# A change to a kernel

A Trainium2 kernel in raw Bass. Each change is traced through the code before it is run; then its result is given, and at the end why.

## The inputs

From the reference program:

~~~python
kernel_name = 'mk_flamingo_gated_d4_seqx_r8_c6f1cf'
~~~

The reference program's inputs, by name, type and shape:

~~~text
x: float32 [4, 256, 128]
ctx_1024: float32 [4, 256, 128]
mask_BxSxS2_bk0: bool [4, 256, 256]
g_xattn: float32 [4]
g_ffn: float32 [4]
L0_xattn_Wq: float32 [128, 128]
L0_xattn_Wk: float32 [128, 128]
L0_xattn_Wv: float32 [128, 128]
L0_xattn_Wo: float32 [128, 128]
L0_ffn_W_Q: float32 [128, 128]
L0_ffn_W_K: float32 [128, 128]
L0_ffn_W_O: float32 [128, 128]
L0_ffn_W_inv: float32 [128, 128]
L0_ffn_V_fwd: float32 [8, 128, 64]
L0_ffn_W_fwd: float32 [8, 128, 64]
L0_ffn_U_fwd: float32 [8, 128, 64]
L0_ffn_b_fwd: float32 [8, 128]
L0_ffn_V_inv: float32 [8, 128, 64]
L0_ffn_W_inv_exp: float32 [8, 128, 64]
L0_ffn_U_inv: float32 [8, 128, 64]
L0_ffn_b_inv: float32 [8, 128]
L0_ffn_router_w1: float32 [128, 128]
L0_ffn_router_b1: float32 [128]
L0_ffn_router_w2: float32 [8, 128]
L0_ffn_router_b2: float32 [8]
L0_ffn_alpha_bi: float32 []
L0_ffn_expert_bias: float32 [8]
L1_xattn_Wq: float32 [1024, 128]
L1_xattn_Wkv: float32 [2048, 128]
L1_xattn_Wo: float32 [128, 1024]
L1_xattn_nbias: float32 [1]
L1_ffn_centroids: float32 [8, 128]
L1_ffn_gamma: float32 [8, 128]
L1_ffn_beta: float32 [8, 128]
L1_ffn_W1: float32 [8, 512, 128]
L1_ffn_b1: float32 [8, 512]
L1_ffn_W2: float32 [8, 128, 512]
L1_ffn_b2: float32 [8, 128]
L2_ffn_kernel: float32 [128, 128]
L2_ffn_bias: float32 [128]
L2_ffn_a: float32 [128, 16]
L2_ffn_b: float32 [16, 128]
L3_xattn_ln_l_w: float32 [128]
L3_xattn_ln_l_b: float32 [128]
L3_xattn_ln_c_w: float32 [128]
L3_xattn_ln_c_b: float32 [128]
L3_xattn_Wq: float32 [128, 1024]
L3_xattn_Wkv: float32 [128, 2048]
L3_xattn_Wo: float32 [1024, 128]
L3_xattn_bo: float32 [128]
L3_ffn_gate_w: float32 [8, 128]
L3_ffn_gate_k: float32 [8, 128, 512]
L3_ffn_up_k: float32 [8, 128, 512]
L3_ffn_down_k: float32 [8, 512, 128]
L3_ffn_sh_gate: float32 [128, 256]
L3_ffn_sh_up: float32 [128, 256]
L3_ffn_sh_down: float32 [256, 128]
~~~

## The kernel

This version passes the check below. Parts that the changes do not touch are left out, as marked.

~~~python
from contextlib import ExitStack
import numpy as np
import concourse.bass as bass
from concourse import mybir
F32 = mybir.dt.float32
F32R = mybir.dt.float32r
U8 = mybir.dt.uint8
ALU = mybir.AluOpType
ACT = mybir.ActivationFunctionType
AX = mybir.AxisListType
P = 128
B, S, D = 4, 256, 128
T = B * S
NT = T // P
# ... lines 15 to 32 left out
for _name, _width in (
    ("ident", P), ("spread", 2 * P), ("lo_q", 1), ("lo_k", 1), ("one_rows", 1), ("head", GH),
# ... lines 35 to 77 left out
def build(nc, x, ctx_tok, ctx_t, mask, small, wa0, wf0, wb1, wf1, wa2, wb3, wf3, out):
    stack = ExitStack()
    with stack:
# ... lines 81 to 85 left out
        res = sb("residual", [P, NT, D])
        xn = sb("normed_tokens", [P, NT, D])
# ... lines 88 to 104 left out
        raw_a = sb("raw_a", [P, E * W_F1])
# ... lines 106 to 126 left out
        ld = {n: sem("loaded_" + n) for n in ("x", "ctx_t", "ctx_tok", "small", "mask", "a0", "f0", "b1", "f1", "a2", "b3", "f3")}
# ... lines 128 to 132 left out
        s_ve = sem("ln_variance_ready")
# ... lines 134 to 149 left out
        def norm_dve_tokens(dve, order, n, src, dst, meanwhile=None):
            if src is xn:
                dve.wait_ge(s_xn, NT * n)
            for t in range(NT):
                order.done(nc.vector.bn_stats(stats[:, t, :], src[:, t, :]))
            order.wait()
            for t in range(NT):
                order.done(nc.vector.bn_aggr(mv[:, t, :], stats[:, t, :]))
            order.wait()
            nc.vector.tensor_scalar(ve[:, :], mv[:, :, 1], EPS, None, ALU.add).then_inc(s_ve, 1)
            dve.wait_ge(s_ve, n + 1)
            if meanwhile is not None:
                meanwhile()
            dve.wait_ge(s_pow, n + 1)
            order.step(nc.vector.tensor_tensor(rt[:, :], rs[:, :], rs[:, :], ALU.mult))
            order.step(nc.vector.tensor_tensor(rt[:, :], rt[:, :], ve[:, :], ALU.mult))
            order.step(nc.vector.tensor_scalar(rt[:, :], rt[:, :], -0.5, 1.5, ALU.mult, ALU.add))
            order.step(nc.vector.tensor_tensor(rs[:, :], rs[:, :], rt[:, :], ALU.mult))
            for t in range(NT):
                nc.vector.tensor_scalar(dst[:, t, :], src[:, t, :], mv[:, t, 0:1], rs[:, t:t + 1],
                                        ALU.subtract, ALU.mult).then_inc(s_xn, 1)
# ... lines 171 to 173 left out
        def norm_pe(pe, n, m, src=xn):
# ... lines 175 to 190 left out
        def norm_dve_split(dve, order, m, hi, lo, from_bank=True):
# ... lines 192 to 209 left out
        def back_dve(dve, order, r, n, signal=None):
            for h in range(2):
                dve.wait_ge(s_rt, 2 * r + h + 1)
                t = res[:, 4 * h:4 * h + 4, :].rearrange("p t d -> p (t d)")
# ... lines 214 to 332 left out
        def small_act(act, c):
            if c == 0:
                act.wait_ge(s_va, 1)
            else:
                act.wait_ge(ld["ctx_tok"], 16)
# ... lines 338 to 383 left out
        def small_dve(dve, order, c, raw, r0, before_last=None):
# ... lines 385 to 493 left out
        def wide_pe(pe, c, m, raw, r0):
# ... lines 495 to 517 left out
                for h in range(2):
                    for kb in range(2):
                        keys = slice(b * S + kb * P, b * S + (kb + 1) * P)
                        last = mm3(ps[:, 2 * (g % 2) + h, kb * S:(kb + 1) * S], [t[:, keys] for t in w_k[h]],
                                   [t[:, b * S:(b + 1) * S] for t in w_q])
                last.then_inc(W["s"].sem, 1)
            def values(i, g):
                b, p = g % 4, g // 4
                at(i, "p", g + 1)
                if g == 0:
                    at(i, "va", 4)
                elif g % 2 == 0:
                    at(i, "pvc", g // 2)
                for kb in range(2):
                    for h in range(2):
                        last = nc.tensor.matmul(ps[DH * h:DH * (h + 1), 4, (b % 2) * S:(b % 2 + 1) * S],
                                                w_v[:, 2 * b + kb, (2 * p + h) * DH:(2 * p + h + 1) * DH],
                                                w_p[g % 3][:, (2 * h + kb) * S:(2 * h + kb + 1) * S],
                                                start=kb == 0, stop=kb == 1)
                last.then_inc(W["pv"].sem, 1)
            def denominators(i, k):
                if k:
                    at(i, "at", k)
                at(i, "ps", 2 * k + 2)
                for h in range(2):
                    for b in range(2):
                        r = BLK * (2 * h + b)
                        last = nc.tensor.matmul(ps[r:r + BLK, 5, 0:S], w_ones, w_ps[b][:, h * S:(h + 1) * S],
                                                start=True, stop=True)
                last.then_inc(W["dn"].sem, 1)
            def spread(i, k):
                at(i, "rec", k + 1)
                for b in range(2):
                    last = nc.tensor.matmul(ps[:, 5, b * S:(b + 1) * S], col("spread", b * P, P), w_rec,
                                            start=True, stop=True)
                last.then_inc(W["rb"].sem, 1)
            def output(i, k):
                at(i, "at", k + 1)
                wo = raw[:, bass.ds(i * W_B + (r0 + 3 * QW + (k // 2) * P), P)]
                for t in range(4):
                    last = nc.tensor.matmul(ps[:, 6, t * P:(t + 1) * P], w_at[:, t * P:(t + 1) * P], wo,
                                            start=True, stop=True)
                last.then_inc(W["o"].sem, 1)
            def body(i, ahead):
                for g in range(8):
                    k = g // 2
                    values(i, g)
                    if g + 2 < 8 or ahead:
                        scores(i, g + 2)
                    if g % 2 == 0:
                        if k >= 1:
                            spread(i, k - 1)
                        if k < 2 or ahead:
                            at(i, "acc", (0, 0, 1, 2)[k])
                            if k == 0:
                                at(i, "va", 4)
                            if k == 1:
                                at(i, "el", 7)
                            project(i, k + 2)
                        if g == 6 and ahead:
                            at(i, "el", 16)
                            value_tiles(4)
                    else:
                        denominators(i, k)
                        if k == 3 and ahead:
                            at(i, "el", 18)
                            value_tiles(5)
                        if k == 1:
                            at(i, "el", 10)
                        elif k == 2:
                            at(i, "acc", 1)
                            if ahead:
                                at(i, "el", 13)
                        elif k == 3:
                            at(i, "acc", 2)
                            if ahead:
                                at(i, "va", 5)
                        if k >= 1:
                            output(i, k - 1)
# ... lines 597 to 606 stand in the diff
            project(0, 0)
            for n in range(4):
                if n < 2:
                    at(0, "el", (1, 3)[n])
                else:
                    at(0, "va", n - 1)
                value_tiles(n)
            at(0, "va", 4)
            project(0, 1)
            pe.wait_ge(s_winit, c + 1)
            scores(0, 0)
            scores(0, 1)
            at(0, "el", 6)
            wide_passes(pe, body)
        def wide_act(act, c, func, bias):
            def at(i, name, k):
                act.wait_ge(W[name].sem, W[name].at(c, i, k))
            def high(i, k):
                h = k % 2
                if k >= 2:
                    at(i, "s", 2 * k - 2)
                at(i, "qk", 2 * k + 1)
                nc.scalar.activation(half(w_q[0], h), bank(6), ACT.Copy).then_inc(W["eh"].sem, 1)
                at(i, "qk", 2 * k + 2)
                for j in range(2):
                    rows = slice(DH * j, DH * (j + 1))
                    nc.scalar.activation(half(w_k[j][0], h)[rows, :], ps[rows, 7, :], ACT.Copy)\
                        .then_inc(W["eh"].sem, 1)
            def sums(i, k):
                at(i, "pv", 2 * k + 2)
                if k:
                    at(i, "at", k)
                nc.scalar.activation(w_pv, bank(4), ACT.Copy).then_inc(W["pvc"].sem, 1)
            def value_tiles(i, n):
                if n >= 4:
                    at(i, "pv", 6 if n < 6 else 8)
                at(i, "vp", n + 1)
                m = n % 4
                nc.scalar.activation(w_v[:, 2 * m:2 * m + 2, :].rearrange("p t c -> p (t c)"),
                                     bank(6 + n % 2), ACT.Copy).then_inc(W["va"].sem, 1)
            def weights(i, g):
                at(i, "y", g + 1)
                p = w_p[g % 8 % 3]
                nc.scalar.activation(p, p, func, bias=bias, scale=0.125).then_inc(W["p"].sem, 1)
            def body(i, ahead):
                high(i, 2)
                for g in range(2, 8):
                    k = g // 2
                    weights(i, g)
                    if g % 2 == 0:
                        sums(i, k - 1)
                    elif k < 2 or ahead:
                        high(i, k + 2)
                if ahead:
                    value_tiles(i, 4)
                sums(i, 3)
                if ahead:
                    weights(i, 8)
                    value_tiles(i, 5)
                    weights(i, 9)
                    value_tiles(i, 6)
                    value_tiles(i, 7)
            high(0, 0)
            for n in range(4):
                value_tiles(0, n)
            high(0, 1)
            weights(0, 0)
            weights(0, 1)
            wide_passes(act, body)
        def wide_pool_init(pool, c, n):
            pool.wait_ge(s_pow, n + 1)
            for j in range(2):
                rows = slice(DH * (1 - j), DH * (2 - j))
                for t in w_k[j]:
                    nc.gpsimd.memset(t[rows, :].bitcast(F32), 0.0).then_inc(s_wcl, 1)
                pool.wait_ge(s_wcl, 4 * c + 2 * (j + 1))
            nc.gpsimd.memset(w_ones, 1.0).then_inc(s_winit, 1)
            pool.wait_ge(s_winit, c + 1)
        def wide_pool(pool, c):
# ... lines 686 to 692 left out
            def body(i, ahead):
                for g in range(2, 10 if ahead else 8):
# ... lines 695 to 705 left out
        def wide_dve(dve, order, c, raw, r0):
# ... lines 707 to 743 left out
            def add(i, k):
# ... lines 745 to 747 left out
                r = xn[:, 4 * h:4 * h + 4, :].rearrange("p t d -> p (t d)")
                nc.vector.tensor_tensor(r, r, bank(6), ALU.add).then_inc(W["acc"].sem, 1)
            def body(i, ahead):
                for k in range(4):
                    if k < 3 or ahead:
# ... lines 753 to 755 left out
                    if k < 2 or ahead:
                        low(i, k + 2)
                    if k < 3 or ahead:
                        bound(i, 2 * k + 3)
                    if k == 1 and ahead:
# ... lines 761 to 777 left out
        def tokens_in(dve, order, n, src):
            for h in range(2):
                r = res[:, 4 * h:4 * h + 4, :].rearrange("p t d -> p (t d)")
# ... lines 781 to 793 left out
        def split_stack(order, w, at, last=False):
# ... lines 795 to 924 left out
        def f0_dve(dve, order):
# ... lines 926 to 949 left out
            dve.wait_ge(ld["f0"], 16)
# ... lines 951 to 957 left out
                    at("u", 0)
                    base = i * (2 * W_F0) + (RF0 + br * W_F0)
                    vw = raw_a[:, bass.ds(base, 2 * P)]
                    nc.vector.tensor_copy(f_vw[br][0], vw).then_inc(F["w"].sem, 1)
                    nc.vector.tensor_copy(f_u[br], raw_a[:, bass.ds(base + 2 * P, P)]).then_inc(F["w"].sem, 1)
                    nc.vector.tensor_copy(f_sel[br], raw_a[:, bass.ds(base + 3 * P, P)]).then_inc(F["w"].sem, 1)
                    at("w", 4 * br + 1)
                    nc.vector.tensor_tensor(f_vw[br][1], vw, f_vw[br][0].bitcast(F32), ALU.subtract)\
                        .then_inc(F["w"].sem, 1)
                def weigh(n):
                    h = n % 2
                    at("xs", n + 1)
                    at("yw", n + 1)
                    order.step(nc.vector.tensor_tensor(f_z[h], f_xs[h], bank(2 + h), ALU.mult))
                    at("u", max(0, n - 1))
                    nc.vector.tensor_tensor(f_zz[h], f_z[h], bank(4 + h), ALU.mult).then_inc(F["z"].sem, 1)
                def add(n):
                    h = n % 2
                    at("u", n + 1)
                    at("acc", max(0, n - 1))
                    nc.vector.tensor_tensor(half(out_t, h), half(out_t, h), bank(6 + h), ALU.add)\
                        .then_inc(F["acc"].sem, 1)
                weights(0)
                weights(1)
                weigh(0)
                weigh(1)
                for n in range(4):
                    add(n)
                    if n + 2 < 4:
                        weigh(n + 2)
            order.end(NKT)
            dve.wait_ge(F["acc"].sem, F["acc"].at(0, NKT, 0))
            dve.wait_ge(s_fb, 1)
            nc.vector.tensor_tensor(out_t[:, :], out_t[:, :], bank(6, 2), ALU.add).then_inc(s_fo, 1)
        G = signals("f1", E // 2, w=10, up=16, a=16, al=16, dn=16, cb=2, cc=2, t=4, acc=4)
        s_gb = sem("f1_bias_product")
        g_w = [(wr[:, 2048 * s:2048 * s + 1024], wr[:, 2048 * s + 1024:2048 * s + 2048]) for s in range(2)]
        g_a = [(wr[:, 4096 + 1024 * k:4608 + 1024 * k], wr[:, 4608 + 1024 * k:5120 + 1024 * k]) for k in range(4)]
        g_wt = wr[:, 8192:9216]
        g_sel = [wr[:, 9216 + 128 * k:9344 + 128 * k] for k in range(2)]
        g_af = [wf[:, 4096 + 512 * k:4608 + 512 * k] for k in range(4)]
        g_cw = wf[:, 1024:2048]
        g_t = [wf[:, 2048 + 512 * k:2560 + 512 * k] for k in range(2)]
        g_shift = wf[:, 3072:3072 + E * NF]
        g_b1 = [wf[:, 3104 + NF * k:3104 + NF * (k + 1)] for k in range(2)]
        PASSES = E // 2
        def passes(eng, body):
            with eng.Fori(0, PASSES - 1) as i:
                body(i, False)
            body(PASSES - 1, True)
        def f1_shifts_pe(pe):
            pe.wait_ge(ld["f1"], 16)
            for e in range(E):
                for f in range(NF):
                    last = nc.tensor.matmul(ps[:, 4, e * NF + f:e * NF + f + 1],
                                            raw_a[:, e * W_F1 + f * P:e * W_F1 + (f + 1) * P], col("beta", e, 1),
                                            start=True, stop=True)
            last.then_inc(s_gb, 1)
        def f1_pe(pe, m):
            pe.wait_ge(s_xf, 2 * m + 2)
            logits_pe(xf, col("centroids"), 5)
            def up(i, n):
                s, h, f = n // 8, n // 4 % 2, n % 4
                if n % 8 == 0:
                    pe.wait_ge(G["w"].sem, G["w"].at(0, i, 5 * s + 5))
                pe.wait_ge(G["a"].sem, G["a"].at(0, i, max(0, n - 2)))
                mm3(ps[:, (0, 1, 2, 7)[n % 4], :], [v[:, f * P:(f + 1) * P] for v in g_w[s % 2]],
                    (half(xh, h), half(xl, h))).then_inc(G["up"].sem, 1)
            def body(i, last_pass):
                def at(name, k):
                    pe.wait_ge(G[name].sem, G[name].at(0, i, k))
                def down(n):
                    s, h, f = n // 8, n // 4 % 2, n % 4
                    at("al", n + 1)
                    if f == 0:
                        at("t", max(0, 2 * (s - 1) + h + 1) if s else 0)
                    last = mm3(bank(3 + h), [v[:, 512 + f * P:512 + (f + 1) * P] for v in g_w[s]], g_a[n % 4],
                               start=f == 0, stop=f == NF - 1)
                    last.then_inc(G["dn"].sem, 1)
# ... lines 1037 to 1043 stand in the diff
                            last = nc.tensor.matmul(bank(5 + h), g_sel[s], half(g_wt, h), start=True, stop=True)
                        last.then_inc(G["cb"].sem, 1)
                    down(n)
            pe.wait_ge(s_xs, 2 * splits(m) + 2)
            up(0, 0)
            up(0, 1)
            stack_pe(pe, 1)
            pe.wait_ge(s_wt, 2)
            passes(pe, body)
            pe.wait_ge(G["acc"].sem, G["acc"].at(0, PASSES, 0))
            back_pe(pe)
        def f1_act(act):
            softmax_act(act, 2, scale=-1.0)
            stack_act(act, 1, g_wt)
            def body(i, last_pass):
                def at(name, k):
                    act.wait_ge(G[name].sem, G[name].at(0, i, k))
                for n in range(16):
                    s, f = n // 8, n % 4
                    at("up", n + 1)
                    at("al", max(0, n - 3))
                    at("dn", max(0, n - 3))
# ... lines 1066 to 1072 stand in the diff
            passes(act, body)
        def f1_pool(pool):
            def body(i, last_pass):
                for n in range(4):
                    h = n % 2
                    pool.wait_ge(G["t"].sem, G["t"].at(0, i, n + 1))
                    pool.wait_ge(G["acc"].sem, G["acc"].at(0, i, max(0, n - 1)))
                    nc.gpsimd.tensor_tensor(half(out_t, h), half(out_t, h), g_t[h], ALU.add).then_inc(G["acc"].sem, 1)
            passes(pool, body)
        def f1_piece(dve, i, s, k):
            def expert(base, n):
                return sm[:, bass.ds(i * (2 * n) + (s * n + SMALL[base][0]), n)]
            w1 = raw_a[:, bass.ds(i * (2 * W_F1) + s * W_F1, 512)]
            w2 = raw_a[:, bass.ds(i * (2 * W_F1) + (s * W_F1 + 512), 512)]
            (hi, lo), gam = g_w[s], expert("gamma", 1)
            if k == 0:
                ins = nc.vector.tensor_scalar(hi[:, 0:512], w1, gam, None, ALU.mult)
            elif k == 1:
                ins = nc.vector.tensor_copy(hi[:, 512:1024], w2)
            elif k == 2:
                dve.wait_ge(G["w"].sem, G["w"].at(0, i, 5 * s + 1))
                ins = nc.vector.scalar_tensor_tensor(out=lo[:, 0:512], in0=w1, scalar=gam,
                                                     in1=hi[:, 0:512].bitcast(F32), op0=ALU.mult, op1=ALU.subtract)
            elif k == 3:
                dve.wait_ge(G["w"].sem, G["w"].at(0, i, 5 * s + 2))
                ins = nc.vector.tensor_tensor(lo[:, 512:1024], w2, hi[:, 512:1024].bitcast(F32), ALU.subtract)
            else:
# ... lines 1100 to 1110 stand in the diff
            pick_max(order, oh, lg, t1, mcol)
            nc.vector.tensor_copy(lg, mcol.unsqueeze(2).to_broadcast((P, NT, E))).then_inc(s_lx, 1)
            dve.wait_ge(s_le, 3)
            order.step(nc.vector.tensor_scalar(ex, ex, 1.0, None, ALU.add))
            order.step(nc.vector.reciprocal(ex, ex))
            order.step(nc.vector.tensor_tensor(ex, ex, oh, ALU.mult))
            dve.wait_ge(s_clear, 2)
            split_stack(order, ex, 0, True)
            def body(i, last_pass):
                def at(name, k):
                    dve.wait_ge(G[name].sem, G[name].at(0, i, k))
                for n in range(16):
                    s, h, f = n // 8, n // 4 % 2, n % 4
                    at("a", n + 1)
                    at("dn", max(0, n - 3))
                    nc.vector.tensor_tensor(g_a[n % 4][1], g_af[n % 4], g_a[n % 4][0].bitcast(F32), ALU.subtract)\
                        .then_inc(G["al"].sem, 1)
                    if n % 8 == 1 or (n % 8 == 5):
                        q = (n - 5) // 4
                        if n > 1:
                            weigh(dve, i, q)
                    if 2 <= n % 8 <= 6 and not (s == 1 and last_pass):
                        k = n % 8 - 2
                        if k == 0:
                            at("dn", 8 * s)
                            at("cb", s)
                        if s == 0:
                            f1_piece(dve, i, 1, k)
                        else:
                            f1_piece(dve, i + 1, 0, k)
                weigh(dve, i, 3)
            def weigh(dve, i, q):
                s, h = q // 2, q % 2
                dve.wait_ge(G["dn"].sem, G["dn"].at(0, i, 4 * q + 4))
                dve.wait_ge(G["cc"].sem, G["cc"].at(0, i, s + 1))
                dve.wait_ge(G["acc"].sem, G["acc"].at(0, i, max(0, q - 1)))
                b2 = sm[:, bass.ds(i * 2 + (s + SMALL["b2"][0]), 1)]
                nc.vector.scalar_tensor_tensor(out=g_t[h], in0=bank(3 + h), scalar=b2, in1=half(g_cw, h),
                                               op0=ALU.add, op1=ALU.mult).then_inc(G["t"].sem, 1)
            passes(dve, body)
        q_s = [sb(f"quant_{n}", [P, 1]) for n in ("max", "all", "scale", "inverse")]
        q_w = sb("quant_weights", [P, D])
        s_qm, s_qa, s_ql, s_qw = [sem("quant_" + n) for n in ("row_max", "all_max", "low_rank", "ready")]
        def quant_pool(pool):
            pool.wait_ge(s_qm, 1)
            nc.gpsimd.partition_all_reduce(q_s[1][:, :], q_s[0][:, :], P, bass.bass_isa.ReduceOp.max).then_inc(s_qa, 1)
        def quant_pe(pe):
            nc.tensor.matmul(ps[:, 4, 0:D], col("lora_a"), col("lora_b"), start=True, stop=True).then_inc(s_ql, 1)
        def quant_dve_max(dve):
            nc.vector.tensor_reduce(q_s[0][:, :], col("quant_w"), AX.X, ALU.max, apply_absolute_value=True).then_inc(s_qm, 1)
        def quant_dve(dve, order):
            dve.wait_ge(s_qa, 1)
            dve.wait_ge(s_ql, 1)
            scale, inv, w = q_s[2][:, :], q_s[3][:, :], q_w[:, :]
            order.step(nc.vector.tensor_scalar(scale, q_s[1][:, :], 1.0 / 7.0, None, ALU.mult))
            order.step(nc.vector.reciprocal(inv, scale))
            order.step(nc.vector.tensor_scalar(w, col("quant_w"), inv, None, ALU.mult))
            order.step(nc.vector.tensor_scalar(w, w, ROUND, None, ALU.add))
            order.step(nc.vector.tensor_scalar(w, w, -ROUND, 7.0, ALU.add, ALU.min))
            order.step(nc.vector.tensor_scalar(w, w, -8.0, scale, ALU.max, ALU.mult))
            nc.vector.tensor_tensor(w, w, ps[:, 4, 0:D], ALU.add).then_inc(s_qw, 1)
        K = signals("f3", E // 2, w=10, gu=16, sg=16, a=16, ah=16, al=16, dn=16, cb=2, cc=2, t=4, acc=4)
        s_kw = sem("f3_shared_weights")
        k_w = [(wr[:, 3072 * s:3072 * s + 1536], wr[:, 3072 * s + 1536:3072 * s + 3072]) for s in range(2)]
        k_a = [(wr[:, 6144 + 512 * k:6656 + 512 * k], wr[:, 7168 + 512 * k:7680 + 512 * k]) for k in range(2)]
        k_wt = wr[:, 8192:9216]
        k_sel = [wr[:, 9216 + 128 * k:9344 + 128 * k] for k in range(2)]
        k_sg = [wf[:, 512 * k:512 * (k + 1)] for k in range(2)]
        k_af = [wf[:, 1024 + 512 * k:1536 + 512 * k] for k in range(2)]
        k_cw = wf[:, 2048:3072]
        k_t = [wf[:, 3072 + 512 * k:3584 + 512 * k] for k in range(2)]
        FULL = [(s, h, f, NF) for s in range(2) for h in range(2) for f in range(NF)]
        SHARED = [(0, h, f, 2) for h in range(2) for f in range(2)]
        def f3_pe(pe, m):
            pe.wait_ge(s_xf, 2 * m + 2)
            logits_pe(xf, col("gate_w"), 5)
            pe.wait_ge(s_xs, 2 * splits(m) + 2)
            def up(i, n, shared=False):
                s, h, f, nf = (SHARED if shared else FULL)[n % 16]
                if h == 0 and f == 0:
                    if shared:
                        pe.wait_ge(s_kw, 2)
                    else:
                        pe.wait_ge(K["w"].sem, K["w"].at(0, i, 5 * (n // 8) + 5))
                pe.wait_ge(K["a"].sem, K["a"].at(0, i, max(0, n - 1)))
                for k in range(2):
                    c0 = (k * nf + f) * P
                    last = mm3(bank(2 * k + n % 2), [v[:, c0:c0 + P] for v in k_w[s]], (half(xh, h), half(xl, h)))
                last.then_inc(K["gu"].sem, 1)
            def body(i, last_pass, shared):
                steps = SHARED if shared else FULL
                def at(name, k):
                    pe.wait_ge(K[name].sem, K[name].at(0, i, k))
                def down(n):
                    s, h, f, nf = steps[n]
                    at("al", n + 1)
                    if f == 0:
                        at("t", 2 * (s - 1) + h + 1 if s else 0)
                    c0 = (2 * nf + f) * P
                    mm3(bank(4 + h), [v[:, c0:c0 + P] for v in k_w[s]], k_a[n % 2], start=f == 0, stop=f == nf - 1)\
                        .then_inc(K["dn"].sem, 1)
                for n in range(len(steps)):
                    if n + 2 < len(steps) or not shared:
                        up(i, n + 2, shared or (last_pass and n + 2 >= 16))
                    if n % 8 == 3 and not shared:
                        s = n // 8
                        at("cc", s)
                        for h in range(2):
                            last = nc.tensor.matmul(bank(6 + h), k_sel[s], half(k_wt, h), start=True, stop=True)
                        last.then_inc(K["cb"].sem, 1)
                    down(n)
            up(0, 0)
            up(0, 1)
            stack_pe(pe, 2)
            pe.wait_ge(s_wt, 3)
            with pe.Fori(0, PASSES - 1) as i:
                body(i, False, False)
            body(PASSES - 1, True, False)
            body(PASSES, True, True)
            pe.wait_ge(K["acc"].sem, K["acc"].at(0, PASSES, 2))
            back_pe(pe)
        def f3_act(act):
            softmax_act(act, 3)
            stack_act(act, 2, k_wt)
            def body(i, shared):
                steps = SHARED if shared else FULL
                def at(name, k):
                    act.wait_ge(K[name].sem, K[name].at(0, i, k))
                def high(n):
                    at("a", n + 1)
                    at("dn", max(0, n - 1))
                    nc.scalar.activation(k_a[n % 2][0], k_af[n % 2], ACT.Copy).then_inc(K["ah"].sem, 1)
                for n in range(len(steps)):
                    at("gu", n + 1)
                    at("a", max(0, n - 1))
# ... lines 1246 to 1252 stand in the diff
                        nc.scalar.activation(k_cw, bank(6, 2), ACT.Copy).then_inc(K["cc"].sem, 1)
                high(len(steps) - 1)
            with act.Fori(0, PASSES - 1) as i:
                body(i, False)
            body(PASSES - 1, False)
            body(PASSES, True)
        def f3_pool(pool):
            def body(i, count):
                for n in range(count):
                    h = n % 2
                    pool.wait_ge(K["t"].sem, K["t"].at(0, i, n + 1))
                    pool.wait_ge(K["acc"].sem, K["acc"].at(0, i, max(0, n - 1)))
                    nc.gpsimd.tensor_tensor(half(out_t, h), half(out_t, h), k_t[h], ALU.add).then_inc(K["acc"].sem, 1)
            with pool.Fori(0, PASSES) as i:
                body(i, 4)
            body(PASSES, 2)
        def f3_piece(dve, i, s, k):
            w = raw_b[:, bass.ds(i * (2 * W_F3) + s * W_F3, W_F3)]
            hi, lo = k_w[s]
            c = slice(768 * (k % 2), 768 * (k % 2 + 1))
            if k < 2:
                ins = nc.vector.tensor_copy(hi[:, c], w[:, c])
            elif k < 4:
                dve.wait_ge(K["w"].sem, K["w"].at(0, i, 5 * s + k - 1))
                ins = nc.vector.tensor_tensor(lo[:, c], w[:, c], hi[:, c].bitcast(F32), ALU.subtract)
            else:
                ins = nc.vector.tensor_copy(k_sel[s], sm[:, bass.ds(i * (2 * P) + (s * P + SMALL["sel_e"][0]), P)])
            ins.then_inc(K["w"].sem, 1)
        def f3_first(dve):
            dve.wait_ge(ld["f3"], 16)
            for k in range(5):
                f3_piece(dve, 0, 0, k)
        def f3_dve(dve, order):
            dve.wait_ge(s_lg, 4)
            order.step(nc.vector.tensor_copy(lg, ps[:, 5, 0:NT * E].rearrange("p (t e) -> p t e", t=NT)))
            softmax_dve(dve, order, 3)
            pick_max(order, oh, ex, t1, mcol)
            order.step(nc.vector.scalar_tensor_tensor(out=lg.rearrange("p t e -> p (t e)"), in0=oh.rearrange("p t e -> p (t e)"),
                                                      scalar=-2.0, in1=ex.rearrange("p t e -> p (t e)"),
                                                      op0=ALU.mult, op1=ALU.add))
            pick_max(order, oh2, lg, t1, mcol)
            order.step(nc.vector.tensor_tensor(oh, oh, oh2, ALU.add))
            order.step(nc.vector.tensor_tensor(ex, ex, oh, ALU.mult))
            dve.wait_ge(s_clear, 3)
            split_stack(order, ex, 0, True)
            def body(i, last_pass, shared):
                steps = SHARED if shared else FULL
                def at(name, k):
                    dve.wait_ge(K[name].sem, K[name].at(0, i, k))
                def low(n):
                    at("ah", n + 1)
                    at("dn", max(0, n - 1))
                    nc.vector.tensor_tensor(k_a[n % 2][1], k_af[n % 2], k_a[n % 2][0].bitcast(F32), ALU.subtract)\
                        .then_inc(K["al"].sem, 1)
                def weigh(q):
                    h = q % 2
                    at("dn", (2 if shared else 4) * (q + 1))
                    at("acc", max(0, q - 1))
                    if shared:
                        ins = nc.vector.tensor_copy(k_t[h], bank(4 + h))
                    else:
                        at("cc", q // 2 + 1)
                        ins = nc.vector.tensor_tensor(k_t[h], bank(4 + h), half(k_cw, h), ALU.mult)
                    ins.then_inc(K["t"].sem, 1)
                for n in range(len(steps)):
                    at("sg", n + 1)
                    at("al", max(0, n - 1))
                    at("ah", max(0, n - 1))
                    nc.vector.tensor_tensor(k_af[n % 2], k_sg[n % 2], bank(2 + n % 2), ALU.mult).then_inc(K["a"].sem, 1)
                    if n >= 1:
                        low(n - 1)
                    if not shared:
                        s = n // 8
                        if n % 4 == 2 and n > 2:
                            weigh((n - 6) // 4)
                        if 2 <= n % 8 <= 6:
                            k = n % 8 - 2
                            if k == 0:
                                at("dn", 8 * s)
# ... lines 1332 to 1348 left out
                weigh(1 if shared else 3)
# ... lines 1350 to 1353 left out
        def split_ctx(dve, order):
            dve.wait_ge(ld["ctx_t"], 16)
            order.step(nc.vector.tensor_copy(ch[:, :], out_t[:, :]))
            nc.vector.tensor_tensor(cl[:, :], out_t[:, :], ch[:, :].bitcast(F32), ALU.subtract).then_inc(s_ctx, 1)
        def mask_cap(dve, order):
            dve.wait_ge(ld["mask"], 16)
# ... lines 1360 to 1365 left out
        def _(sp):
            def load(dst, src, name):
                sp.dma_start(dst, src).then_inc(ld[name], 16)
            load(res[:, :, :], x, "x")
# ... lines 1370 to 1378 left out
            sp.wait_ge(F["w"].sem, F["w"].at(0, NKT, 0))
            load(raw_a[:, :], wf1, "f1")
            sp.wait_ge(G["w"].sem, G["w"].at(0, PASSES, 0))
            load(raw_a[:, RB3:RB3 + NQ * W_B], wb3, "b3")
            sp.wait_ge(W["acc"].sem, W["acc"].at(0, NQ, 0))
            sp.wait_ge(A["w"].sem, A["w"].at(1, NG, 0))
            load(raw_b[:, :], wf3, "f3")
            sp.wait_ge(s_res, 2)
            sp.dma_start(out, res[:, :, :]).then_inc(s_out, 16)
            sp.wait_ge(s_out, 16)
        @block.gpsimd
        def _(pool):
            nc.gpsimd.memset(mhalf[:, :], -0.5).then_inc(s_init, 1)
            pool.wait_ge(s_init, 1)
            norm_pool(pool, 0)
            small_pool(pool, 0)
            quant_pool(pool)
            norm_pool(pool, 1)
            clear_pool(pool, 0, 3, (f_ones, 1.0), (f_wt.bitcast(F32), 0.0), (stk, 0.0))
            norm_pool(pool, 2)
            wide_pool_init(pool, 0, 2)
            wide_pool(pool, 0)
            norm_pool(pool, 3)
            clear_pool(pool, 1, 5, (g_wt.bitcast(F32), 0.0), (stk, 0.0))
            f1_pool(pool)
            small_pool(pool, 1)
            norm_pool(pool, 4)
            norm_pool(pool, 5)
            norm_pool(pool, 6)
            norm_pool(pool, 7)
            norm_pool(pool, 8)
            wide_pool_init(pool, 1, 8)
            wide_pool(pool, 1)
            norm_pool(pool, 9)
            clear_pool(pool, 2, 6, (k_wt.bitcast(F32), 0.0))
            f3_pool(pool)
        @block.scalar
        def _(act):
            act.wait_ge(ld["small"], 16)
            nc.scalar.activation(gate[:, :], col("gates"), ACT.Tanh).then_inc(s_gate, 1)
            norm_act(act, 0, f32=False, high=xh)
            act.wait_ge(s_vp, 1)
            nc.scalar.activation(a_vall, bank(0, 2), ACT.Copy).then_inc(s_va, 1)
            small_act(act, 0)
            small_out_act(act)
            norm_act(act, 1, high=xh)
            f0_act(act)
            norm_act(act, 2, f32=False, high=xh)
            wide_act(act, 0, ACT.Square, col("nbias"))
            norm_act(act, 3, high=xh)
            f1_act(act)
            norm_act(act, 4, f32=False, high=xh)
            small_act(act, 1)
            norm_act(act, 5, w=col("ln_c_w"), b=col("ln_c_b"))
            norm_act(act, 6)
            norm_act(act, 7, w=col("ln_l_w"), b=col("ln_l_b"))
            wide_act(act, 1, ACT.Exp, 0.0)
            norm_act(act, 8, high=xh)
            f3_act(act)
        @block.vector
        def _(dve):
            order = Order(dve, s_dve)
            dve.wait_ge(ld["small"], 16)
            quant_dve_max(dve)
            dve.wait_ge(ld["x"], 16)
            norm_dve_tokens(dve, order, 0, res, xn, lambda: small_weights(dve, 0, 0, raw_a, RA0, ld["a0"]))
            norm_dve_split(dve, order, 0, xh, xl)
            split_ctx(dve, order)
            dve.wait_ge(s_gate, 1)
            small_dve(dve, order, 0, raw_a, RA0, lambda: (f0_weights(dve, order), mask_cap(dve, order)))
            quant_dve(dve, order)
            back_dve(dve, order, 0, 0)
            norm_dve_tokens(dve, order, 1, res, xn)
            norm_dve_split(dve, order, 1, xh, xl)
            f0_dve(dve, order)
            back_dve(dve, order, 1, 1)
            norm_dve_tokens(dve, order, 2, res, xn, lambda: wide_weights(dve, 0, 0, raw_b, RB1, ld["b1"]))
            norm_dve_split(dve, order, 2, xh, xl)
            order.step(nc.vector.memset(xn[:, :, :], 0.0))
# ... lines 1458 to 1465 stand in the diff
            norm_dve_tokens(dve, order, 4, res, xn, lambda: small_weights(dve, 1, 0, raw_b, RA2, ld["a2"]))
            norm_dve_split(dve, order, 4, xh, xl)
            small_dve(dve, order, 1, raw_b, RA2, lambda: norm_dve_tokens(dve, order, 5, ctok, ctok))
            dve.wait_ge(A["att"].sem, A["att"].at(1, NG, 0))
            tokens_in(dve, order, 4, a_att)
            norm_dve_tokens(dve, order, 6, res, xn, lambda: norm_dve_split(dve, order, 5, ch, cl, False))
            for h in range(2):
                dve.wait_ge(s_rt, 2 * 3 + h + 1)
                r = xn[:, 4 * h:4 * h + 4, :]
                order.done(nc.vector.tensor_tensor(r, bank(6 + h).rearrange("p (t d) -> p t d", t=4),
                                                   col("quant_bias").unsqueeze(1).to_broadcast((P, 4, D)), ALU.add))
            order.wait()
            tokens_in(dve, order, 5, xn)
            norm_dve_tokens(dve, order, 7, res, xn, lambda: wide_weights(dve, 1, 0, raw_a, RB3, ld["b3"]))
            norm_dve_tokens(dve, order, 8, xn, xn)
            norm_dve_split(dve, order, 7, xh, xl, False)
            order.step(nc.vector.tensor_copy(xn[:, :, :], col("bo").unsqueeze(1).to_broadcast((P, NT, D))))
            wide_dve(dve, order, 1, raw_a, RB3)
            dve.wait_ge(W["acc"].sem, W["acc"].at(1, NQ, 0))
            tokens_in(dve, order, 6, xn)
            norm_dve_tokens(dve, order, 9, res, xn, lambda: f3_first(dve))
            norm_dve_split(dve, order, 8, xh, xl)
            f3_dve(dve, order)
            back_dve(dve, order, 4, 7, s_res)
        @block.tensor
        def _(pe):
            pe.wait_ge(ld["small"], 16)
            norm_pe(pe, 0, 0)
            pe.wait_ge(ld["ctx_t"], 16)
            for t in range(NT):
                last = nc.tensor.matmul(ps[:, t // 4, (t % 4) * P:(t % 4 + 1) * P], out_t[:, t * P:(t + 1) * P],
                                        col("wv0"), start=True, stop=True)
            last.then_inc(s_vp, 1)
            pe.wait_ge(s_va, 1)
            pe.wait_ge(s_ctx, 1)
            small_pe(pe, 0, 0)
            quant_pe(pe)
            small_out_pe(pe)
            norm_pe(pe, 1, 1)
            f0_pe(pe, 1)
            norm_pe(pe, 2, 2)
            wide_pe(pe, 0, 2, raw_b, RB1)
            f1_shifts_pe(pe)
            norm_pe(pe, 3, 3)
            f1_pe(pe, 3)
            norm_pe(pe, 4, 4)
            small_pe(pe, 1, 4)
            norm_pe(pe, 5, 5, ctok)
            norm_pe(pe, 6, 6)
            pe.wait_ge(s_xf, 2 * 6 + 2)
            pe.wait_ge(s_qw, 1)
            tokens_pe(xf, q_w[:, :])
            norm_pe(pe, 8, 7)
            wide_pe(pe, 1, 7, raw_a, RB3)
            norm_pe(pe, 9, 8)
            f3_pe(pe, 8)
def tokens_first(a):
    return np.ascontiguousarray(a.reshape(NT, P, D).transpose(1, 0, 2))
def small_heads(wq, wk):
    a = np.zeros((P, NG, W_A), np.float32)
    for g in range(NG):
        for j in range(GH):
            r = (g * GH + j) * DH8
            for rep in range(3):
                at = BLK * j + DH8 * rep
                a[:, g, at:at + DH8] = wq[r:r + DH8, :].T
                a[:, g, P + at:P + at + DH8] = wk[r:r + DH8, :].T
    return a.reshape(P, NG * W_A)
def kernel(**inputs):
    import concourse.bacc as _bacc
    from concourse.bass_utils import run_bass_kernel_spmd as _run
    arrays = layout({k: np.asarray(v) for k, v in inputs.items()})
    nc = _bacc.Bacc("TRN2", target_bir_lowering=False, num_devices=1)
    aps = {n: nc.dram_tensor("in_" + n, a.shape, mybir.dt.from_np(a.dtype), kind="ExternalInput").ap()
           for n, a in arrays.items()}
    out = nc.dram_tensor("out_tokens", (P, NT, D), F32, kind="ExternalOutput").ap()
    build(nc, out=out, **aps)
    r = _run(nc, [{"in_" + n: a for n, a in arrays.items()}], core_ids=[0])
    got = np.asarray(r.results[0]["out_tokens"])
    return np.ascontiguousarray(got.transpose(1, 0, 2)).reshape(B, S, D)
def layout(v):
# ... lines 1547 to 1554 left out
    put("spread", (r[:, None] == BLK * (2 * (c[None, :] % P // DH) + c[None, :] // P)).astype(f))
# ... lines 1556 to 1635 left out
~~~

## The check

Each version is built for the chip and then run in the instruction-level simulator with its race detector on. The run must end, and the outputs must be finite and agree with the reference within bounds. A version can fail by a data race, a semaphore race, a deadlock, NaN or inf, wrong values, a read of memory that it has not written, or a refusal by the build. The simulator fills memory that was never written with NaN and refuses most reads of bytes that still belong to an earlier tile. The race detector takes semaphore waits and drains, with what follows from them, as order. Queue order serves between TensorE's matmuls and transposes, except in the row-tile case below; on another engine it does not order a compute instruction's write after an earlier compute instruction's read, whatever the distance. It also counts as data races, when nothing orders them, two engines on one PSUM bank and 32-partition quadrant, reads included; two matmuls from different row tiles of one tiling mode into one bank and quadrant; and two Pool instructions in which different Q7 cores both read or both write the same 16 partitions, the cores being counted from each operand's start partition. A wait on an engine's compute instruction covers its earlier compute instructions. Most reads of SBUF or PSUM bytes last written under another tensor's name are refused, padding included.

## Change 1, to the kernel above

~~~diff
--- before.py
+++ after.py
@@ -597,10 +597,10 @@
                 at(i, "acc", 3)
                 if ahead:
                     value_tiles(6)
+                spread(i, 3)
+                if ahead:
                     at(i, "va", 6)
                     value_tiles(7)
-                spread(i, 3)
-                if ahead:
                     at(i, "va", 7)
                 output(i, 3)
             pe.wait_ge(s_xs, 2 * splits(m) + 2)
@@ -1037,7 +1037,7 @@
                 for n in range(16):
                     if n + 2 < 16 or not last_pass:
                         up(i, n + 2)
-                    if n % 8 == 3:
+                    if n % 8 == 2:
                         s = n // 8
                         at("cc", s)
                         for h in range(2):
@@ -1066,7 +1066,7 @@
                     b, hidden = g_b1[s][:, f:f + 1], bank((0, 1, 2, 7)[n % 4])
                     nc.scalar.activation(g_af[n % 4], hidden, ACT.Relu, bias=b).then_inc(s_act, 1)
                     nc.scalar.activation(g_a[n % 4][0], hidden, ACT.Relu, bias=b).then_inc(G["a"].sem, 1)
-                    if n % 8 == 3:
+                    if n % 8 == 4:
                         at("cb", s + 1)
                         at("t", 2 * s)
                         nc.scalar.activation(g_cw, bank(5, 2), ACT.Copy).then_inc(G["cc"].sem, 1)
@@ -1100,11 +1100,14 @@
                 nc.vector.tensor_tensor(g_b1[s], g_shift[:, bass.ds(i * (2 * NF) + s * NF, NF)], expert("b1", NF), ALU.add)
                 ins = nc.vector.tensor_copy(g_sel[s], expert("sel_e", P))
             ins.then_inc(G["w"].sem, 1)
-        def f1_first(dve, order):
+        def f1_first(dve):
+            dve.wait_ge(ld["f1"], 16)
+            for k in range(4):
+                f1_piece(dve, 0, 0, k)
+        def f1_shifts_dve(dve, order):
             dve.wait_ge(s_gb, 1)
             order.step(nc.vector.tensor_copy(g_shift, ps[:, 4, 0:E * NF]))
-            for k in range(5):
-                f1_piece(dve, 0, 0, k)
+            f1_piece(dve, 0, 0, 4)
         def f1_dve(dve, order):
             dve.wait_ge(s_lg, 3)
             order.step(nc.vector.tensor_copy(lg, ps[:, 5, 0:NT * E].rearrange("p (t e) -> p t e", t=NT)))
@@ -1246,7 +1249,7 @@
                     nc.scalar.activation(k_sg[n % 2], bank(n % 2), ACT.Silu).then_inc(K["sg"].sem, 1)
                     if n >= 1:
                         high(n - 1)
-                    if n % 8 == 4 and not shared:
+                    if n % 8 == 5 and not shared:
                         s = n // 8
                         at("cb", s + 1)
                         at("t", 2 * s)
@@ -1458,8 +1461,9 @@
             wide_dve(dve, order, 0, raw_b, RB1)
             dve.wait_ge(W["acc"].sem, W["acc"].at(0, NQ, 0))
             tokens_in(dve, order, 2, xn)
-            norm_dve_tokens(dve, order, 3, res, xn, lambda: f1_first(dve, order))
+            norm_dve_tokens(dve, order, 3, res, xn, lambda: f1_first(dve))
             norm_dve_split(dve, order, 3, xh, xl)
+            f1_shifts_dve(dve, order)
             f1_dve(dve, order)
             tokens_in(dve, order, 3, xn)
             back_dve(dve, order, 2, 3)
~~~

### Trace

**Step 1, the diff in order.**
- `wide_pe` tail: `spread(i, 3)` (bank 5) moves ahead of the `va` 6 wait and `value_tiles(7)` (bank 7).
- `f1_pe`: the two `g_sel`/`g_wt` matmuls into banks 5 and 6 (sem `cb`) move from n%8==3 to n%8==2.
- `f1_act`: the copy of banks 5 and 6 to `g_cw` (sem `cc`) moves from n%8==3 to n%8==4.
- `f1_first`: now waits on `ld["f1"]` and runs pieces 0..3; a new `f1_shifts_dve` waits on `s_gb`, reads bank 4 into `g_shift`, then runs piece 4.
- `f3_act`: the copy of banks 6 and 7 to `k_cw` moves from n%8==4 to n%8==5.
- Vector program: the lambda changes, and `f1_shifts_dve` runs after `norm_dve_split(…3…)`.

**Step 2, `wide_pe` tail.** With `ahead`, the order is now `value_tiles(6)`, `spread(i, 3)`, wait `va` 6, `value_tiles(7)`, wait `va` 7, `output(i, 3)`.
- Bank 7: tile 5 was there. ACT's `value_tiles(i, 5)` makes `va` 6, and that wait still stands before tile 7.
- Bank 6: tile 6's evacuation is `va` 7, still before `output`.
- Bank 5: `spread` has its own `at(i, "rec", k + 1)`, so `rec` 4 says the reciprocals of `denominators(3)` are taken. The `va` waits guarded other banks.
- Can `rec` 4 need tile 7? ACT's `value_tiles(i, 7)` is the last thing in its pass, and `rec` 4 follows `dn` 4, issued at g=7. The DVE side is left out, but no printed line makes it need tile 7.
- In the last pass the order is `spread`, `output`, as before.

**Step 3, f1 combine operands on PE.** At n=2, `at("cc", 0)` means all of the previous pass's copies; at n=10, `at("cc", 1)` means this pass's first copy.
- Is `g_sel[1]` ready at n=10? `up(i, 8)` is issued at n=6 and waits `w` at 5*1+5=10, which includes piece 4. `g_sel[0]` is covered by `up(0, 0)` waiting `w` 5, and in later passes by `up(i, 16)`, which waits 15.
- Can DVE overwrite `g_sel[0]` too early? Piece (i+1, 0, 4) is at DVE n=14, after `at("cb", 1)` at n=10. `g_sel[1]` in pass i+1 follows `at("cb", 0)`, the whole previous pass. Both remain closed.
- Bank 5 held the logits. DVE copies them to `lg` before the stack work, and PE enters `passes` only after `pe.wait_ge(s_wt, 2)`. Other f1 writes inside `passes` go to banks 0, 1, 2, 7 and 3, 4.

**Step 4, f1 cycle test.** ACT n=4 waits `up` 5, issued at PE n=2 just before the `cb` matmuls, and `al` 1, `dn` 1. It makes `a` 5, then waits `cb` 1 (PE n=2) and `t` 0.
- DVE n=5 needs `a` 6 (ACT n=5), then `weigh(0)` needs `cc` 1 from ACT n=4 and `dn` 4. ACT n=5 needs `al` 2, `dn` 2 and `up` 6, all available earlier.
- PE n=8 needs `t` 1 from DVE n=5. PE n=10 needs `cc` 1 from ACT n=4.
- ACT n=12 needs `up` 13 and `cb` 2, both from PE n=10, and `t` 2. That is `weigh(1)` at DVE n=9, needing `a` 10 and `dn` 8. PE n=12's `t` 2 is the same event.
- `weigh(2)` at DVE n=13 needs `cc` 2 (ACT n=12), `dn` 12 and `acc` 1. Pool supplies `acc` from `t` alone.
- Next pass: PE n=2 needs two earlier copies, done at ACT n=12. ACT n=4 waits `t` 0 of that pass, four earlier increments, so `weigh(3)` has read `g_cw`. No ring forms.

**Step 5, early pieces.** `s_gb` was a wait on PE and so covered all of `wide_pe`. Without it, do pieces 0..3 overwrite `wr[:, 0:2048]` while layer 2 still reads?
- Before the norm, DVE waits `W["acc"].at(0, NQ, 0)`. Each `acc` add reads bank 6 after `output`, PE's last wide matmul, and a wait on it covers PE's earlier reads.
- ACT's last wide instruction, `sums(3)`, feeds `pvc`, then the attention rows, then that output. Pool's sums of ACT's weights (`ps`) feed PE's `denominators` before that. The DVE wait on its own `acc` covers its own older accesses.
- `raw_a` is valid through `dve.wait_ge(ld["f1"], 16)`, the semaphore of that load itself. Its 16 means all data landed, per the Trainium skill's DMA page.
- Pieces 2 and 3 still wait `w` 1 and 2 for the high parts. Nothing in pieces 0..3 touches `g_shift`.

**Step 6, moved bank 4 read.** `f1_shifts_pe` writes bank 4; DVE now reads it after norm 3. Which PE writes can come between?
- `f1_pe` issues logits into bank 5, then `up(0, 0)`, which waits `w` 5. Only piece 4 completes that count, and it follows the copy, itself an `order.step`. `up`, the stack work and bank 4's `down` all come after that.
- `norm_pe(pe, 3, 3)` is the other candidate. Formerly the copy preceded the normalized tokens and so these transposes; now nothing holds them back. Its banks are in left-out lines. `norm_pe(0, 0)` is followed without a wait by products into banks 0 and 1, which hints that it uses other banks, but no printed line shows it using bank 4. This is a residual risk, not a finding.
- `g_shift` in `wf[:, 3072:…]` is written later than before and read only by piece 4. `order.step` orders that read. Both operands are legal for VectorE: one PSUM source, fp32 output in SBUF.

**Step 7, startup cycle and release.** PE issues `f1_shifts_pe` before `norm_pe(3)`, so `s_gb` cannot depend on DVE's later point. DVE's split waits on transposes already reachable. PE then waits `w` 5, which DVE gives before waiting on `s_lg` 3; logits precede `up`, so both proceed. ACT's first Relu follows `up` 1, hence piece 4's `g_b1`. The later `b3` load waits on every `G["w"]`, including piece 4, which waits `s_gb`, so PE's reads of `raw_a` are also finished.

**Step 8, f3 copy.** PE makes `cb` 1 at n=3 and `cb` 2 at n=11. ACT copies at n=5 and n=13.
- DVE `weigh(0)` is at n=6, after needing `sg` 7, which ACT makes after its n=5 copy. PE n=8 wants `t` 1 from it, and PE n=11 wants `cc` 1.
- ACT n=13 wants `t` 2: `weigh(1)` at DVE n=10 needs `sg` 11 and `dn` 8. `high(12)` needs `a` 13 and `dn` 11, reachable by PE n=10.
- `weigh(2)` at DVE n=14 needs `sg` 15, after the second copy. `k_cw` is rewritten only after `t` 2. Every wait points backward.

**Step 9, forecast.** No fault follows from the printed lines. The riskiest new access is the late bank 4 read; `up` waiting on `w` 5 holds off the f1 writes, while `norm_pe`'s unseen banks remain the doubt. A pass is expected.

Verdict before the run: it passes the check (chance of passing: 82 in 100).

### Result

The version passed the check.

## Why change 1 passed

A near version failed with a data race:

~~~text
RaceCondition: Single-core race (core 0)
READ(raw_a) without proper synchronization with prior op WRITE(raw_a) that updates loaded_f1 to 16, but this READ only waited on loaded_f1 >= 0. The prior op is SDMA packets on HWDGE queue of SP (qSPDynamicHW) engines 0,1,2,3,4,5,6,7,8,9,10,11,12,13,14,15 (#9 on engine 0).
Prior Instruction I-63 :  SP DMACopy wait:S[f0_w]>=32 out=[dt.float32@raw_a_set:[[8192, 128], [1, 8192]]] in=[dt.float32@in_wf1_set:[[8192, 128], [1, 8192]]] queue=qSPDynamicHW mode=Copy oob_is_err=True cce_op=AluOpType.bypass single_packet=False ant_dge_precooked=True  update:S[loaded_f1]+=16
[cut]
~~~

From that version to this one:

~~~diff
--- before.py
+++ after.py
@@ -1102,4 +1102,5 @@
             ins.then_inc(G["w"].sem, 1)
         def f1_first(dve):
+            dve.wait_ge(ld["f1"], 16)
             for k in range(4):
                 f1_piece(dve, 0, 0, k)
~~~

The easiest place to break was `f1_first`. In the passing kernel it began with `dve.wait_ge(s_gb, 1)`. PE raises `s_gb` in `f1_shifts_pe`, whose first line is `pe.wait_ge(ld["f1"], 16)`, so that one wait also told VectorE that `raw_a` held the f1 weights.

The change moves the `s_gb` wait into `f1_shifts_dve`, with the copy to `g_shift` and piece 4. Pieces 0 to 3 still read `raw_a` as `w1` and `w2`, now ahead of that wait. The new line `dve.wait_ge(ld["f1"], 16)` replaces the lost order directly.

The near version differs by that line alone. Its message names a READ of `raw_a` that "only waited on loaded_f1 >= 0" against I-63, the SP DMA from `in_wf1` that raises `loaded_f1` by 16. The reader is cut; likely it is piece 0.

The deciding rule is the check's, shown in the message: a read must be ordered after the load, by semaphore waits or drains and what follows from them. The Trainium skill's DMA page agrees that only the full 16 means all data landed.

The bank 4 copy also moved later. `up(0, 0)` waits for `w` 5, which needs piece 4 after the copy, so bank 4's `down` products stay behind it.

On a chip. No chip run of this version is shown, and a pass in the simulator leaves that open.

The trace in hindsight. Step 5 decided it: it saw that the early pieces lose `s_gb` and named the `ld["f1"]` wait that covers `raw_a`; the near run confirms that half. Its release of `wr` through `W["acc"]` agrees with the pass.

Step 6 has one false phrase: "followed without a wait by products into banks 0 and 1". One wait stands between, `pe.wait_ge(ld["ctx_t"], 16)`, though it is on a load. The hint about `norm_pe`'s banks rested on left-out lines; the pass settles that doubt for the simulator, with no race on bank 4.

Step 2's `rec` supply also rested on unseen VectorE lines, and no deadlock occurred. The counts in steps 3, 4 and 8 recompute correctly.

To carry over. When work is hoisted ahead of a semaphore wait, list everything that wait implied through the other engine, such as a DMA load that engine had waited for, and check that the hoisted reads have their own wait for each.
